# A change to a kernel

A Trainium2 kernel in raw Bass. Each change is traced through the code before it is run; then its result is given, and at the end why.

## The inputs

From the reference program:

~~~python
kernel_name = 'mk_adaln_ffn_d2_seqx_r8_970bf7'
~~~

The reference program's inputs, by name, type and shape:

~~~text
x: float32 [2, 512, 128]
cond_1024: float32 [2, 128]
itok_BxS_2_50255: int32 [2, 512]
L0_cond_weight: float32 [128, 128]
L0_ffn_w1: float32 [512, 128]
L0_ffn_conv_w: float32 [512, 1, 3]
L0_ffn_conv_b: float32 [512]
L0_ffn_w2: float32 [128, 512]
L1_cond_time_maa_k: float32 [128]
L1_cond_time_maa_r: float32 [128]
L1_cond_w_recept: float32 [128, 128]
L1_cond_w_key: float32 [16, 128, 256]
L1_cond_w_value: float32 [16, 256, 128]
L1_ffn_gamma_x: float32 [128]
L1_ffn_gamma_slot: float32 [128]
L1_ffn_slot_embeds: float32 [8, 64, 128]
L1_ffn_w1: float32 [128, 512]
L1_ffn_w2: float32 [512, 128]
~~~

## The kernel

This version passes the check below. Parts that the changes do not touch are left out, as marked.

~~~python
import concourse.bass as bass
from concourse import mybir
from contextlib import ExitStack
def adaln_ffn_depth2_kernel(
    nc: bass.Bass,
    x: bass.AP,
    cond: bass.AP,
    token_ids: bass.AP,
    l0_cond_w: bass.AP,
    l0_w1: bass.AP,
    l0_conv_w: bass.AP,
    l0_conv_b: bass.AP,
# ... lines 13 to 24 left out
):
# ... lines 26 to 31 left out
    X = mybir.AxisListType.X
    P = 128
    B, S, D = x.shape
    H = l0_w1.shape[0]
    E, _, F = w_key.shape
    NS = slot_embeds.shape[0] * slot_embeds.shape[1]
    F1 = l1_w1.shape[1]
    N = B * S
    C = max(4, N // E)
    T = N // P
    TB = S // P
    HC = H // P
    FC = F // P
    JS = NS // P
# ... lines 46 to 48 left out
    HALF = S
# ... lines 50 to 54 left out
    NL = B * (JS + TB)
    assert D == P and S == 512 and N == E * C and EPT == 2 and JS == 4 and TB == 4 and B == 2 and HC == 4
    MAGIC = 12582912.0
    NOWHERE = 4096.0
    IN_SCALE = float(D) ** -0.5
    HASH = 5099 % E
    ctx = ExitStack()
    with ctx:
        def sb(name, shape, dt=fp32):
            return ctx.enter_context(nc.sbuf_tensor(name, shape, dt))
        def sem(name):
            return ctx.enter_context(nc.semaphore(name))
        x_sb = sb("x_sb", [P, T, D])
        w0 = sb("w0", [P, D])
        w1_sb = sb("w1_sb", [P, HC, D])
        w2_sb = sb("w2_sb", [P, H])
# ... lines 71 to 80 left out
        wr = sb("wr", [P, D])
        wkey = sb("wkey", [P, E, F])
        wval = sb("wval", [P, E, FC, D])
        se = sb("se", [P, JS, D])
        v1 = sb("v1", [P, F1])
        v2 = sb("v2", [P, KF, D])
        ident = sb("ident", [P, P])
        ones = sb("ones", [P, P])
# ... lines 89 to 93 left out
        magic = sb("magic", [P, 2])
        neghalf = sb("neghalf", [P, TB])
        ys = sb("ys", [P, 2, B])
        w0sq = sb("w0sq", [P, D])
        dcol = sb("dcol", [P, 2, B])
        ddiag = sb("ddiag", [P, B, P])
        dvec = sb("dvec", [P, B, D])
        xTs = sb("xTs", [P, B, S])
        x1 = sb("x1", [P, T, D])
        xqf = sb("xqf", [P, T, D])
        xqh = sb("xqh", [P, B, S], fp32r)
        xql = sb("xql", [P, B, S], fp32r)
        stat = sb("stat", [P, 12, T])
        beta = sb("beta", [P, 8])
        w1t = sb("w1t", [P, HC, D])
        w2t = sb("w2t", [P, H])
        wq1T = sb("wq1T", [P, H], fp32r)
        wq2T = sb("wq2T", [P, HC, D], bf16)
        conv = sb("conv", [P, 2, S])
        g = sb("g", [P, B, HC, S])
        hr2 = sb("hr2", [P, 2, H])
        hq = sb("hq", [P, 2, HC, P], bf16)
        xn = sb("xn", [P, T, D])
# ... lines 117 to 119 left out
        onehot = sb("onehot", [P, T, E], bf16)
        picked = sb("picked", [P, T, E])
# ... lines 122 to 127 left out
        xT = sb("xT", [P, B, S + 1])
        xk = sb("xk", [P, 2, 2 * P])
        xr = sb("xr", [P, B, S])
        xkh = sb("xkh", [P, 2, P], fp32r)
        xkl = sb("xkl", [P, 2, P], fp32r)
        wrT = sb("wrT", [P, D])
# ... lines 134 to 138 left out
        gate = sb("gate", [P, B, S])
        dx = gate
        zraw = x1[:, :, :].rearrange("p t d -> p (t d)")
        zn = xqf
        zsq = xTs
        conv4 = [conv[:, 0, :], conv[:, 1, :], xTs[:, 0, :], xTs[:, 1, :]]
        zTh = xqh
        zTl = xql
        sen = w1t
        seT = w2t
        seTh = wq1T
        seTl = sb("seTl", [P, NS], fp32r)
        rowsum = sb("rowsum", [P, 3, NL])
        PR = NQ * QUAD * FC * C // S
        prob = hsq[:, :, :, :, :].rearrange("p q a c n -> p (q a c n)").rearrange("p (r n) -> p r n", r=PR)
        dispP = wkey[:, :, :].rearrange("p e f -> p (e f)").rearrange("p (b i n) -> p b i n", b=B, i=TB)
        combP = wval[:, :, :, :].rearrange("p e c d -> p (e c d)").rearrange("p (b j n) -> p b j n", b=B, j=JS)
        slotsT = gate
        hT = g
        proc = slotrow[:, :].rearrange("p (b j d) -> p b j d", b=B, j=JS)
# ... lines 159 to 162 left out
        def bank(k):
            return ps[:, 512 * k:512 * k + 512]
        x_in = [sem(f"x_in{b}") for b in range(B)]
        w0_in = sem("w0_in")
        w1_in = sem("w1_in")
        w2_in = sem("w2_in")
# ... lines 169 to 183 left out
        zTl_ready = sem("zTl_ready")
        zTh_ready = sem("zTh_ready")
# ... lines 186 to 195 left out
        wabs_ready = sem("wabs_ready")
        wsum_ready = sem("wsum_ready")
        beta_ready = sem("beta_ready")
        w1t_ready = sem("w1t_ready")
        w2t_ready = sem("w2t_ready")
        w1T_ready = sem("w1T_ready")
        w2T_ready = sem("w2T_ready")
        wq1_ready = sem("wq1_ready")
# ... lines 204 to 239 left out
        count_ready = sem("count_ready")
        route_ops = sem("route_ops")
# ... lines 242 to 248 left out
        sestat = sem("sestat")
        serms = sem("serms")
        sen_ready = sem("sen_ready")
# ... lines 252 to 258 left out
        hsq_ready = sem("hsq_ready")
        rlog_ready = sem("rlog_ready")
        gate_ready = sem("gate_ready")
        eo_ready = sem("eo_ready")
        eoh_ready = sem("eoh_ready")
# ... lines 264 to 269 stand in the diff
        zn_ready = sem("zn_ready")
        znT_ready = sem("znT_ready")
        zT_ready = sem("zT_ready")
        logit_ready = sem("logit_ready")
        max_ready = sem("max_ready")
# ... lines 275 to 281 left out
        slotsT_ready = sem("slotsT_ready")
# ... lines 283 to 295 left out
        TURNS = []
        for step in range(STEPS):
            if step < T:
                TURNS.append(("G", step))
            if 0 <= step - 2 < T:
# ... lines 301 to 310 stand in the diff
        def tail_bank(kind, n):
            return bank(RING[TURNS.index((kind, n))])
        def wait_tail_bank(pe, kind, n):
            at = TURNS.index((kind, n))
            earlier = [m for m in range(at) if RING[m] == RING[at]]
            if earlier:
                before, m = TURNS[earlier[-1]]
                pe.wait_ge(EMPTIED[before], m + 1)
        def mix_bank(t):
            return bank((4, 5, 7)[t % 3])[:, 0:D]
        def is_dispatch(u):
            return u % (JS + TB) < JS
        def n_dispatch(u):
            return JS * (u // (JS + TB)) + min(u % (JS + TB) + 1, JS)
        def n_combine(u):
            return u + 1 - n_dispatch(u)
        LAG = 3
        block = ctx.enter_context(nc.Block())
        @block.sync
        def _(sp):
# ... lines 331 to 333 left out
            sp.dma_start(w1_sb[:, :, :], l0_w1.rearrange("(c p) d -> p c d", p=P)).then_inc(w1_in, 16)
            sp.dma_start(w2_sb[:, :], l0_w2).then_inc(w2_in, 16)
# ... lines 336 to 339 left out
            sp.dma_start(se[:, :, :], slot_embeds.rearrange("e t d -> (e t) d").rearrange("(j p) d -> p j d", p=P))\
# ... lines 341 to 354 left out
        def _(pool):
            pool.memset(ones[:, :], 1.0).then_inc(const_ready, 1)
            pool.memset(ident[:, :], 0.0).then_inc(const_ready, 1)
            pool.memset(upper[:, :], 1.0).then_inc(const_ready, 1)
            pool.wait_ge(const_ready, 3)
            pool.affine_select(out=ident[:, :], in_=ident[:, :], compare_op=ALU.not_equal, fill=1.0,
# ... lines 361 to 366 left out
            pool.memset(magic[:, 0:1], MAGIC).then_inc(const_ready, 1)
            pool.memset(magic[:, 1:2], -MAGIC).then_inc(const_ready, 1)
            pool.memset(neghalf[:, :], -0.5).then_inc(const_ready, 1)
# ... lines 370 to 372 left out
                      allow_small_or_imprecise_dtypes=True).then_inc(const_ready, 1)
            pool.wait_ge(dcol_ready, 1)
            pool.wait_ge(const_ready, 10)
            pool.tensor_tensor(dcol[:, 1, :], dcol[:, 0, :], neghalf[:, 0:B], ALU.pow).then_inc(drms_ready, 1)
            pool.wait_ge(slot_ready, 1)
# ... lines 378 to 388 stand in the diff
                    pool.wait_ge(disp_added, j + 1)
                pool.tensor_scalar(permT[:, j, :], slotrow[:, :], slot_id[:, j:j + 1], None, ALU.is_equal)\
# ... lines 391 to 398 stand in the diff
        def _(act):
            act.dma_start(crows[:, :], cond).then_inc(cond_in, 16)
            act.dma_start(w0[:, :], l0_cond_w).then_inc(w0_in, 16)
            act.dma_start(ids[:, :], token_ids.rearrange("b (t p) -> (b t) p", p=P)).then_inc(ids_in, 16)
            act.wait_ge(const_ready, 1)
            act.activation(spare[:, 0:1], ones[:, 0:1], ACT.Silu).then_inc(table_in, 1)
            act.wait_ge(xT0_ready, 1)
            act.wait_ge(mod_ops, 2)
            act.activation(xTs[:, 0, :], bank(0), ACT.Copy, scale=ys[:, 0, 0:1]).then_inc(xTs_ready, 1)
            act.wait_ge(drow_ready, 1)
            act.activation(dvec[:, :, :].rearrange("p b d -> p (b d)"), bank(2)[:, 0:B * D], ACT.Copy)\
                .then_inc(dvec_ready, 1)
            act.wait_ge(const_ready, 9)
# ... lines 412 to 430 stand in the diff
                               bias=magic[:, 1:2]).then_inc(wq2_ready, 1)
            def slot_rows(half):
                act.wait_ge(row_ready, half + 1)
                act.activation(slotrow[:, HALF * half:HALF * half + HALF], bank(7), ACT.Copy)\
                    .then_inc(slotrow_ready, 1)
            def centre_tap(k):
# ... lines 437 to 443 left out
                act.activation(conv4[k % 4], h_bank(k), ACT.Identity, bias=cb[:, c:c + 1],
                               scale=cwb[:, c, 1:2]).then_inc(centre_ready, 1)
# ... lines 446 to 448 left out
            def round_hidden(t):
# ... lines 450 to 453 left out
                act.activation(hr2[:, t % 2, :], tail_bank("G", t), ACT.Identity, bias=magic[:, 0:1],
                               scale=stat[:, 5, t:t + 1]).then_inc(hround_ready, 1)
            def take_hidden(t):
# ... lines 457 to 459 left out
                act.activation(hq[:, t % 2, :, :], tail_bank("Q", t).rearrange("p (c n) -> p c n", c=HC),
                               ACT.Identity, bias=magic[:, 1:2]).then_inc(hq_ready, 1)
            def take_xT(q):
                b, o = q // 2, 2 * P * (q % 2)
                act.wait_ge(xnT_ready, q + 1)
                act.activation(xT[:, b, 1 + o:1 + o + 2 * P], tail_bank("N", q)[:, 0:2 * P], ACT.Copy).then_inc(xT_ready, 1)
            def take_xk_hi(t):
# ... lines 467 to 469 left out
                act.activation(xkh[:, t % 2, :], tail_bank("K", t)[:, 0:P], ACT.Copy).then_inc(xkh_ready, 1)
# ... lines 471 to 501 left out
            act.activation(dispT[:, 0:HALF], bank(0), ACT.Copy).then_inc(dispA_ready, 1)
            act.wait_ge(wrT_ready, 1)
            act.activation(wrT[:, :], bank(3)[:, 0:D], ACT.Copy).then_inc(wrTs_ready, 1)
# ... lines 505 to 511 left out
            act.activation(seT[:, :], bank(2), ACT.Copy, scale=beta[:, 3:4]).then_inc(seT_ready, 1)
            for b in range(B):
                act.wait_ge(rlog_ready, b + 1)
                act.activation(gate[:, b, :], bank(b), ACT.Sigmoid).then_inc(gate_ready, 1)
            act.activation(spare[:, 1:2], ones[:, 0:1], ACT.Exp).then_inc(table_in, 1)
            for hf in range(NH):
# ... lines 518 to 534 stand in the diff
                    act.wait_ge(probT_ready, u - PR + 1)
                act.activation(prob[:, u % PR, :], bank(u % 4), ACT.Exp, bias=rowsum[:, 0, u:u + 1],
                               accum_out=rowsum[:, 1, u:u + 1]).then_inc(exp_ready, 1)
            def take_dispP(u):
                b, j = u // (JS + TB), u % (JS + TB)
                act.wait_ge(probT_ready, u + 1)
                act.activation(dispP[:, b, :, P * j:P * j + P], bank(4 + u % 2).rearrange("p (i n) -> p i n", i=TB),
                               ACT.Copy).then_inc(dispP_ready, 1)
            for u in range(NL + LAG):
                if u == 3:
                    take_zn_hi(1)
                if u < NL:
                    exponent(u)
                if u >= LAG and is_dispatch(u - LAG):
                    take_dispP(u - LAG)
# ... lines 550 to 555 left out
        def _(dve):
# ... lines 557 to 559 left out
            dve.tensor_scalar(ys[:, 0, :], condT[:, :], IN_SCALE, None, ALU.mult).then_inc(mod_ops, 1)
            dve.wait_ge(mod_ops, 2)
            dve.tensor_tensor(ys[:, 1, :], ys[:, 0, :], ys[:, 0, :], ALU.mult).then_inc(mod_ops, 1)
            dve.wait_ge(w0_in, 16)
            dve.tensor_tensor(w0sq[:, :], w0[:, :], w0[:, :], ALU.mult).then_inc(mod_ops, 1)
# ... lines 565 to 567 left out
            dve.tensor_scalar(idi[:, 1, :], idi[:, 0, :], float(HASH), None, ALU.mult).then_inc(id_ops, 1)
            dve.wait_ge(dsum_ready, 1)
            dve.tensor_scalar(dcol[:, 0, :], bank(5)[:, 0:B], 1e-8, None, ALU.add).then_inc(dcol_ready, 1)
# ... lines 571 to 573 left out
            dve.tensor_scalar(xTs[:, 1, :], bank(1), ys[:, 0, 1:2], None, ALU.mult).then_inc(mod_ops, 1)
            dve.wait_ge(id_ops, 3)
            dve.tensor_copy(idf[:, :], idi[:, 2, :]).then_inc(id_ops, 1)
            dve.wait_ge(const_ready, 7)
            dve.wait_ge(drms_ready, 1)
# ... lines 579 to 596 stand in the diff
                dve.wait_ge(dvec_ready, 1)
                dve.tensor_tensor(x1[:, c, :], bank(3 + b).rearrange("p (t d) -> p t d", t=TB),
                                  dvec[:, b, :].unsqueeze(1).to_broadcast([P, TB, D]), ALU.mult)\
                    .then_inc(x1_ready, 1)
                dve.wait_ge(x1_ready, b + 1)
                dve.tensor_reduce(stat[:, 0, c], x1[:, c, :], X, ALU.max, apply_absolute_value=True)\
                    .then_inc(xstat, 1)
            def scale_of(b, part):
                c = slice(TB * b, TB * b + TB)
                if part == 0:
                    dve.wait_ge(xstat, 3 * b + 1)
                    dve.tensor_scalar(stat[:, 1, c], stat[:, 0, c], 1e-5, 1.0 / 127.0, ALU.max, ALU.mult)\
                        .then_inc(xstat, 1)
                else:
                    dve.wait_ge(xstat, 3 * b + 2)
                    dve.reciprocal(stat[:, 2, c], stat[:, 1, c]).then_inc(xstat, 1)
            def rescale(b):
                for t in range(TB * b, TB * b + TB):
                    if b == 0:
                        dve.wait_ge(xround, t + 1)
                    else:
                        dve.wait_ge(xround_act, t - TB + 1)
                    dve.tensor_scalar(xqf[:, t, :], xqf[:, t, :], MAGIC, stat[:, 1, t:t + 1],
                                      ALU.subtract, ALU.mult).then_inc(xq_ready, 1)
# ... lines 621 to 637 stand in the diff
                    .then_inc(xround, 1)
            rescale(0)
# ... lines 640 to 645 stand in the diff
            scale_of(1, 0)
            dve.wait_ge(route_ops, 2)
            dve.tensor_scalar(route[:, 1, :], route[:, 0, :], float(C), NOWHERE, ALU.is_gt, ALU.mult)\
                .then_inc(route_ops, 1)
# ... lines 650 to 669 stand in the diff
                dve.tensor_scalar(stat[:, 10, 0:JS], stat[:, 11, 0:JS], 1e-24, None, ALU.max).then_inc(sestat, 1)
            def columns():
                dve.wait_ge(vcols_ready, 1)
                dve.tensor_copy(xT[:, :, 0:1], condT[:, :].unsqueeze(2)).then_inc(edge_ready, 1)
                dve.tensor_scalar(beta[:, 2:3], gx[:, :], float(D) ** 0.5, None, ALU.mult).then_inc(gam_ready, 1)
                dve.tensor_scalar(beta[:, 3:4], gs[:, :], gx[:, :], float(D), ALU.mult, ALU.mult).then_inc(gam_ready, 1)
            def outer_tap(k, first):
                c, h, cv = k % HC, h_bank(k), conv4[k % 4]
                if first:
                    dve.wait_ge(centre_ready, k + 1)
                    dve.scalar_tensor_tensor(cv[:, 1:S], h[:, 0:S - 1], cwb[:, c, 0:1], cv[:, 1:S],
                                             ALU.mult, ALU.add).then_inc(taps_done, 1)
                else:
                    dve.wait_ge(taps_done, 2 * k + 1)
                    dve.scalar_tensor_tensor(cv[:, 0:S - 1], h[:, 1:S], cwb[:, c, 2:3], cv[:, 0:S - 1],
                                             ALU.mult, ALU.add).then_inc(taps_done, 1)
            def hidden_scale(t, part):
                if part == 0:
                    dve.wait_ge(gT_ready, t + 1)
                    dve.tensor_reduce(stat[:, 4, t:t + 1], tail_bank("G", t), X, ALU.max,
                                      apply_absolute_value=True).then_inc(hstat, 1)
                elif part == 1:
                    dve.wait_ge(hstat, 4 * t + 1)
                    dve.tensor_scalar(stat[:, 7, t:t + 1], stat[:, 4, t:t + 1], 1e-5, 1.0 / 127.0,
                                      ALU.max, ALU.mult).then_inc(hstat, 1)
                else:
                    dve.wait_ge(hstat, 4 * t + 2)
                    dve.reciprocal(stat[:, 5, t:t + 1], stat[:, 7, t:t + 1]).then_inc(hstat, 1)
                    dve.tensor_scalar(stat[:, 6, t:t + 1], stat[:, 7, t:t + 1], beta[:, 5:6], None, ALU.mult)\
                        .then_inc(hstat, 1)
            def residual(t):
                dve.wait_ge(o_ready, t + 1)
                dve.wait_ge(hstat, 4 * t + 4)
                dve.scalar_tensor_tensor(xn[:, t, :], tail_bank("O", t)[:, 0:D], stat[:, 6, t:t + 1], x_sb[:, t, :],
                                         ALU.mult, ALU.add).then_inc(xn_ready, 1)
            def token_shift(q):
# ... lines 706 to 710 left out
                dve.tensor_tensor(dx[:, b, o:o + 2 * P], xT[:, b, o:o + 2 * P], cur, ALU.subtract).then_inc(dx_ready, 1)
# ... lines 712 to 714 left out
                dve.scalar_tensor_tensor(xk[:, q % 2, :], dx[:, b, o:o + 2 * P], mk[:, :], cur, ALU.mult, ALU.add)\
                    .then_inc(xk_ready, 1)
            def gate_input(b):
                dve.scalar_tensor_tensor(xr[:, b, :], dx[:, b, :], mr[:, :], xT[:, b, 1:S + 1], ALU.mult, ALU.add)\
                    .then_inc(xr_ready, 1)
            def take_xk_lo(t):
                dve.wait_ge(xkh_ready, t + 1)
                dve.tensor_tensor(xkl[:, t % 2, :], tail_bank("K", t)[:, 0:P], xkh[:, t % 2, :], ALU.subtract)\
                    .then_inc(xkl_ready, 1)
            def outer_taps(k):
# ... lines 725 to 743 stand in the diff
                    hidden_scale(s, 0)
                    hidden_scale(s, 1)
                if 0 <= s - 2 < T:
                    residual(s - 2)
                if s < T:
                    hidden_scale(s, 2)
                if 0 <= s - 5 < T:
                    take_xk_lo(s - 5)
                if k < NCH:
                    outer_taps(k)
# ... lines 754 to 759 stand in the diff
                gate_input(b)
            for q in range(NQ):
                dve.wait_ge(hrel_ready, q + 1)
                dve.tensor_tensor(hsq[:, q, :, :, :].rearrange("p a c n -> p (a c n)"), hrel[:, q % 2, :],
                                  bank(4 + q), ALU.mult).then_inc(hsq_ready, 1)
# ... lines 765 to 767 left out
            dve.tensor_tensor(seTl[:, :], seT[:, :], seTh[:, :], ALU.subtract).then_inc(seT_halves, 1)
            for hf in range(NH):
                dve.wait_ge(eoh_ready, hf + 1)
                hs = slice(HALF * hf, HALF * hf + HALF)
                dve.tensor_tensor(eol[:, hs], bank(2 + hf), eoh[:, hs], ALU.subtract).then_inc(eol_ready, 1)
            def gated(b):
# ... lines 774 to 794 stand in the diff
                if u == 4:
                    take_zn_lo(1)
                if u < NL:
                    dve.wait_ge(logit_ready, u + 1)
                    dve.tensor_reduce(rowsum[:, 0, u:u + 1], bank(u % 4), X, ALU.max, negate=True)\
                        .then_inc(max_ready, 1)
                if 2 <= u < NL + 2:
                    v = u - 2
                    dve.wait_ge(exp_ready, v + 1)
                    dve.reciprocal(rowsum[:, 2, v:v + 1], rowsum[:, 1, v:v + 1]).then_inc(den_ready, 1)
                    if is_dispatch(v):
                        dve.wait_ge(den_ready, v + 1)
                        dve.tensor_scalar(prob[:, v % PR, :], prob[:, v % PR, :], rowsum[:, 2, v:v + 1], None,
                                          ALU.mult).then_inc(prob_ready, 1)
                v = u - LAG
                if v >= 0 and not is_dispatch(v):
                    b, i = v // (JS + TB), v % (JS + TB) - JS
# ... lines 812 to 818 stand in the diff
                dve.wait_ge(down_ready, b + 1)
                dve.tensor_copy(proc[:, b, :, :], bank(6).rearrange("p (j d) -> p j d", j=JS)).then_inc(proc_ready, 1)
                for i in range(TB):
                    t = TB * b + i
                    u = (JS + TB) * b + JS + i
                    dve.wait_ge(mix_ready, t + 1)
                    dve.wait_ge(den_ready, u + 1)
                    dve.scalar_tensor_tensor(res[:, t, :], mix_bank(t), rowsum[:, 2, u:u + 1],
                                             xn[:, t, :], ALU.mult, ALU.add).then_inc(res_ready, 1)
        @block.tensor
        def _(pe):
            mm = nc.tensor.matmul
            turn = nc.tensor.transpose
            pe.wait_ge(const_ready, 6)
            pe.wait_ge(cond_in, 16)
            turn(bank(6)[:, 0:B], crows[:, :], ident[0:B, 0:B]).then_inc(condT_ready, 1)
            for b in range(B):
                pe.wait_ge(x_in[b], 16)
                for i in range(TB):
                    last = turn(bank(b)[:, P * i:P * i + P], x_sb[:, TB * b + i, :], ident[:, :])
                last.then_inc(xT0_ready, 1)
            pe.wait_ge(mod_ops, 4)
            mm(bank(5)[:, 0:B], w0sq[:, :], ys[:, 1, :], start=True, stop=True).then_inc(dsum_ready, 1)
            def modulated(b):
# ... lines 843 to 846 left out
                for i in range(TB):
                    last = mm(bank(3 + b)[:, D * i:D * i + D], xTs[:, b, P * i:P * i + P], w0[:, :],
                              start=True, stop=True)
                last.then_inc(modl_ready, 1)
            modulated(0)
            pe.wait_ge(id_ops, 4)
            turn(bank(7)[:, 0:T], idf[:, :], ident[0:T, 0:T]).then_inc(ecolT_ready, 1)
# ... lines 854 to 862 stand in the diff
            mm(cnt, upper[:, :], oh, start=True, stop=False)
            for k in range(1, T):
                last = mm(cnt[:, E * k:T * E], onesb[:, :], oh[:, 0:(T - k) * E], start=False, stop=(k == T - 1))
            last.then_inc(count_ready, 1)
            def turn_xq(b):
                pe.wait_ge(xq_ready, TB * (b + 1))
                for i in range(TB):
                    last = turn(bank((0, 4)[b])[:, P * i:P * i + P], xqf[:, TB * b + i, :], ident[:, :])
                last.then_inc(xqT_ready, 1)
            turn_xq(0)
            pe.wait_ge(w1t_ready, 2)
# ... lines 874 to 879 stand in the diff
            def turn_w2():
                pe.wait_ge(w2t_ready, 2)
                for c in range(HC):
                    last = turn(bank(6)[:, P * c:P * c + P], w2t[:, P * c:P * c + P], ident[:, :])
                last.then_inc(w2T_ready, 1)
            def slot_rows(half):
# ... lines 886 to 890 left out
                mm(bank(7), ones[:, :], diag[:, TB * half:TB * half + TB, :].rearrange("p t n -> p (t n)"),
                   start=True, stop=True).then_inc(row_ready, 1)
            def hidden(k):
                b, c = k // HC, k % HC
                if k == 0:
                    pe.wait_ge(wq1_ready, 1)
# ... lines 897 to 901 left out
                mm(h_bank(k), wq1T[:, P * c:P * c + P], xqh[:, b, :], start=True, stop=False)
                mm(h_bank(k), wq1T[:, P * c:P * c + P], xql[:, b, :], start=False, stop=True)\
                    .then_inc(h_ready, 1)
            def turn_g(t):
                b, i = t // TB, t % TB
                pe.wait_ge(g_ready, HC * (b + 1))
                if t == 0:
                    pe.wait_ge(slotrow_ready, NH)
                    pe.wait_ge(vcols_ready, 1)
                wait_tail_bank(pe, "G", t)
                for c in range(HC):
                    last = turn(tail_bank("G", t)[:, P * c:P * c + P], g[:, b, c, P * i:P * i + P], ident[:, :])
                last.then_inc(gT_ready, 1)
            def turn_hq(t):
                pe.wait_ge(hround_ready, t + 1)
                wait_tail_bank(pe, "Q", t)
                for c in range(HC):
                    last = turn(tail_bank("Q", t)[:, P * c:P * c + P], hr2[:, t % 2, P * c:P * c + P],
                                ident[:, :])
                last.then_inc(hqT_ready, 1)
            def down0(t):
# ... lines 923 to 926 left out
                for c in range(HC):
                    last = mm(tail_bank("O", t)[:, 0:D], hq[:, t % 2, c, :], wq2T[:, c, :], start=(c == 0), stop=(c == HC - 1))
                last.then_inc(o_ready, 1)
            def turn_xn(q):
                pe.wait_ge(xn_ready, 2 * (q + 1))
                wait_tail_bank(pe, "N", q)
                for i in range(2):
                    last = turn(tail_bank("N", q)[:, P * i:P * (1 + i)], xn[:, 2 * q + i, :], ident[:, :])
                last.then_inc(xnT_ready, 1)
            def turn_xk(t):
                pe.wait_ge(xk_ready, t // 2 + 1)
                wait_tail_bank(pe, "K", t)
                turn(tail_bank("K", t)[:, 0:P], xk[:, (t // 2) % 2, P * (t % 2):P * (t % 2) + P], ident[:, :])\
                    .then_inc(xkT_ready, 1)
            def dispatch(t):
                pe.wait_ge(perm_ready, t + 1)
                pe.wait_ge(xkl_ready, t + 1)
                for half in range(NH):
                    pm = one_hot(t)[:, HALF * half:HALF * half + HALF]
                    mm(bank(half), xkh[:, t % 2, :], pm, start=(t == 0), stop=False)
                for half in range(NH):
                    pm = one_hot(t)[:, HALF * half:HALF * half + HALF]
                    last = mm(bank(half), xkl[:, t % 2, :], pm, start=False, stop=(t == T - 1))
# ... lines 950 to 980 stand in the diff
            last.then_inc(senT_ready, 1)
            pe.wait_ge(wr_in, 16)
            turn(bank(3)[:, 0:D], wr[:, :], ident[:, :]).then_inc(wrT_ready, 1)
            pe.wait_ge(key_in, 16)
            pe.wait_ge(hq_ready, T)
            for q in range(NQ):
# ... lines 987 to 990 left out
                for a in range(QUAD):
                    e = QUAD * q + a
                    for c in range(FC):
                        o = (FC * a + c) * C
                        last = mm(bank(4 + q)[:, o:o + C], wkey[:, e, P * c:P * c + P], dispT[:, C * e:C * e + C],
# ... lines 996 to 1000 left out
            for b in range(B):
                mm(bank(b), wrT[:, :], xr[:, b, :], start=True, stop=True).then_inc(rlog_ready, 1)
            pe.wait_ge(val_in, 16)
            pe.wait_ge(seT_ready, 1)
            for j in range(J):
                for a in range(EPT):
                    e = EPT * j + a
                    pe.wait_ge(hsq_ready, e // QUAD + 1)
                    eo = bank(2 + j // TB)[C * a:C * a + C, D * (j % TB):D * (j % TB) + D]
                    for c in range(FC):
                        last = mm(eo, hsq[:, e // QUAD, e % QUAD, c, :], wval[:, e, c, :],
# ... lines 1012 to 1015 left out
            pe.wait_ge(hsq_ready, NQ)
            def turn_zraw(b):
                pe.wait_ge(z_ready, b + 1)
                for i in range(TB):
# ... lines 1020 to 1042 stand in the diff
                if is_dispatch(u):
                    o = P * k
                    (wh, wl), (mh, ml) = (seTh[:, o:o + P], seTl[:, o:o + P]), (zTh[:, b, :], zTl[:, b, :])
                else:
# ... lines 1047 to 1054 stand in the diff
                    pe.wait_ge(prob_ready, n_dispatch(u))
                if u >= 2:
                    if is_dispatch(u - 2):
                        pe.wait_ge(dispP_ready, n_dispatch(u - 2))
                    else:
                        pe.wait_ge(combP_ready, n_combine(u - 2))
                for i in range(4):
                    last = turn(bank(4 + u % 2)[:, P * i:P * i + P], prob[:, u % PR, P * i:P * i + P], ident[:, :])
                last.then_inc(probT_ready, 1)
# ... lines 1064 to 1074 stand in the diff
                pe.wait_ge(slotsT_ready, b + 1)
                for k in range(KF):
                    n = KF * b + k
                    if n >= 4:
                        pe.wait_ge(hT_ready, n - 3)
                    mm(bank(n % 4), v1[:, P * k:P * k + P], slotsT[:, b, :], start=True, stop=True)\
                        .then_inc(up_ready, 1)
            def down1(b):
                pe.wait_ge(hT_ready, KF * (b + 1))
                if b == 0:
                    pe.wait_ge(slotsT_ready, B)
                else:
                    pe.wait_ge(proc_ready, b)
                for j in range(JS):
                    for k in range(KF):
                        last = mm(bank(6)[:, D * j:D * j + D], hT[:, b, k, P * j:P * j + P], v2[:, k, :],
                                  start=(k == 0), stop=(k == KF - 1))
                last.then_inc(down_ready, 1)
            def combine(b):
                pe.wait_ge(proc_ready, b + 1)
                pe.wait_ge(combP_ready, TB * (b + 1))
                for i in range(TB):
                    t = TB * b + i
                    if t >= 3:
                        pe.wait_ge(res_ready, t - 2)
                    for j in range(JS):
# ... lines 1101 to 1108 stand in the diff
                    logits(u)
                if u >= LAG:
                    turn_prob(u - LAG)
                if u == 2:
# ... lines 1113 to 1121 stand in the diff
            down1(1)
            combine(1)
_INS = ['x', 'cond_1024', 'itok_BxS_2_50255', 'L0_cond_weight', 'L0_ffn_w1', 'L0_ffn_conv_w', 'L0_ffn_conv_b',
        'L0_ffn_w2', 'L1_cond_time_maa_k', 'L1_cond_time_maa_r', 'L1_cond_w_recept', 'L1_cond_w_key',
        'L1_cond_w_value', 'L1_ffn_gamma_x', 'L1_ffn_gamma_slot', 'L1_ffn_slot_embeds', 'L1_ffn_w1', 'L1_ffn_w2']
_OUTS = [((2, 512, 128), 'float32')]
def kernel(**inputs):
# ... lines 1129 to 1134 left out
    for name in _INS:
        a = _np.ascontiguousarray(inputs[name])
        arrays[f"in_{name}_dram"] = a
        args.append(nc.dram_tensor(f"in_{name}_dram", a.shape, _mybir.dt.from_np(a.dtype), kind="ExternalInput").ap())
    for i, (shape, dtype) in enumerate(_OUTS):
        dt = _mybir.dt.from_np(_np.dtype(dtype))
        args.append(nc.dram_tensor(f"out_{i}_dram", shape, dt, kind="ExternalOutput").ap())
# ... lines 1142 to 1145 left out
~~~

## The check

Each version is built for the chip and then run in the instruction-level simulator with its race detector on. The run must end, and the outputs must be finite and agree with the reference within bounds. A version can fail by a data race, a semaphore race, a deadlock, NaN or inf, wrong values, a read of memory that it has not written, or a refusal by the build. The simulator fills memory that was never written with NaN and refuses most reads of bytes that still belong to an earlier tile.

## Change 1, to the kernel above

~~~diff
--- before.py
+++ after.py
@@ -264,6 +264,7 @@
         eol_ready = sem("eol_ready")
         y_ready = sem("y_ready")
         z_ready = sem("z_ready")
+        zsq_ready = sem("zsq_ready")
         zsum_ready = sem("zsum_ready")
         zclip_ready = sem("zclip_ready")
         zrms_ready = sem("zrms_ready")
@@ -301,10 +302,12 @@
                 TURNS.append(("O", step - 2))
             if 0 <= step - 1 < T:
                 TURNS.append(("Q", step - 1))
-            if 0 <= step - 5 < T:
+            if 0 <= step - 5 < T and step % 2 == 0:
                 TURNS.append(("K", step - 5))
             if lag_of_pair(step) is not None:
                 TURNS.append(("N", lag_of_pair(step)))
+            if 0 <= step - 5 < T and step % 2 == 1:
+                TURNS.append(("K", step - 5))
         EMPTIED = {"G": hround_ready, "Q": hq_ready, "O": xn_ready, "N": xT_ready, "K": xkl_ready}
         FOUR = TURNS.index(("G", 4))
         RING = [4 + n % 4 if n < FOUR else (2, 3, 4, 5, 6, 7)[(n - FOUR) % 6] for n in range(len(TURNS))]
@@ -378,11 +381,11 @@
             pool.wait_ge(const_ready, NCONST)
             pool.tensor_tensor(diag[:, :, :], ident[:, :].unsqueeze(1).to_broadcast([P, T, P]),
                                route[:, 3, :].unsqueeze(2).to_broadcast([P, T, P]), ALU.mult).then_inc(diag_ready, 1)
-            pool.wait_ge(sestat, 2)
-            pool.tensor_tensor(rowsum[:, 2, 0:JS], stat[:, 10, 0:JS], neghalf[:, 0:JS], ALU.pow).then_inc(serms, 1)
             for t in range(T):
                 pool.tensor_scalar(one_hot(t), iota_s[:, :], route[:, 3, t:t + 1], None, ALU.is_equal)\
                     .then_inc(perm_ready, 1)
+            pool.wait_ge(sestat, 2)
+            pool.tensor_tensor(rowsum[:, 2, 0:JS], stat[:, 10, 0:JS], neghalf[:, 0:JS], ALU.pow).then_inc(serms, 1)
             pool.wait_ge(slotrow_ready, NH)
             for j in range(J):
                 if j >= NP:
@@ -391,8 +394,6 @@
                     .then_inc(permT_ready, 1)
             for b in range(B):
                 c = slice(TB * b, TB * b + TB)
-                pool.wait_ge(zsum_ready, TB * (b + 1))
-                pool.tensor_scalar(stat[:, 8, c], stat[:, 0, c], 1e-24, None, ALU.max).then_inc(zclip_ready, 1)
                 pool.wait_ge(zclip_ready, b + 1)
                 pool.tensor_tensor(stat[:, 9, c], stat[:, 8, c], neghalf[:, :], ALU.pow).then_inc(zrms_ready, 1)
         @block.scalar
@@ -412,19 +413,17 @@
             act.wait_ge(beta_ready, 2)
             act.activation(w1t[:, :, :].rearrange("p c d -> p (c d)"), w1_sb[:, :, :].rearrange("p c d -> p (c d)"),
                            ACT.Identity, bias=magic[:, 0:1], scale=beta[:, 6:7]).then_inc(w1t_ready, 1)
-            act.wait_ge(w2_in, 16)
-            act.activation(w2t[:, :], w2_sb[:, :], ACT.Identity, bias=magic[:, 0:1], scale=beta[:, 7:8])\
-                .then_inc(w2t_ready, 1)
             def take_xq_hi(b):
                 act.wait_ge(xqT_ready, b + 1)
                 act.activation(xqh[:, b, :], bank((0, 4)[b]), ACT.Copy).then_inc(xqh_ready, 1)
-            act.wait_ge(w1T_ready, 1)
-            act.activation(wq1T[:, :], bank(5), ACT.Identity, bias=magic[:, 1:2]).then_inc(wq1_ready, 1)
             take_xq_hi(0)
             for t in range(TB, T):
                 act.wait_ge(xstat, 6)
                 act.activation(xqf[:, t, :], x1[:, t, :], ACT.Identity, bias=magic[:, 0:1],
                                scale=stat[:, 2, t:t + 1]).then_inc(xround_act, 1)
+            act.wait_ge(beta_ready, 4)
+            act.activation(w2t[:, :], w2_sb[:, :], ACT.Identity, bias=magic[:, 0:1], scale=beta[:, 7:8])\
+                .then_inc(w2t_ready, 1)
             def take_w2():
                 act.wait_ge(w2T_ready, 1)
                 act.activation(wq2T[:, :, :], bank(6).rearrange("p (c d) -> p c d", c=HC), ACT.Identity,
@@ -518,17 +517,14 @@
                 act.wait_ge(eo_ready, hf + 1)
                 act.activation(eoh[:, HALF * hf:HALF * hf + HALF], bank(2 + hf), ACT.Copy).then_inc(eoh_ready, 1)
             def z_squares(b):
-                act.wait_ge(zT_ready, b + 1)
-                for i in range(TB):
-                    t = TB * b + i
-                    act.activation(zsq[:, b, P * i:P * i + P], bank(6 + b)[:, P * i:P * i + P], ACT.Square,
-                                   accum_out=stat[:, 0, t:t + 1]).then_inc(zsum_ready, 1)
+                act.wait_ge(z_ready, b + 1)
+                act.activation(zsq[:, b, :], zraw[:, S * b:S * b + S], ACT.Square).then_inc(zsq_ready, 1)
             def take_zn_hi(b):
                 act.wait_ge(znT_ready, b + 1)
-                act.activation(zTh[:, b, :], bank(6 + b), ACT.Copy).then_inc(zTh_ready, 1)
+                act.activation(zTh[:, b, :], bank((3, 7)[b]), ACT.Copy).then_inc(zTh_ready, 1)
             z_squares(0)
+            z_squares(1)
             take_zn_hi(0)
-            z_squares(1)
             def exponent(u):
                 act.wait_ge(max_ready, u + 1)
                 if u >= PR:
@@ -579,18 +575,15 @@
             for b in range(B):
                 dve.tensor_scalar(ddiag[:, b, :], ident[:, :], dcol[:, 1, b:b + 1], None, ALU.mult)\
                     .then_inc(ddiag_ready, 1)
+            dve.wait_ge(w1_in, 16)
+            dve.tensor_reduce(beta[:, 0:1], w1_sb[:, :, :].rearrange("p c d -> p (c d)"), X, ALU.add,
+                              apply_absolute_value=True).then_inc(wabs_ready, 1)
             dve.wait_ge(ecolT_ready, 1)
             dve.tensor_copy(ecol[:, :], bank(7)[:, 0:T]).then_inc(ecol_ready, 1)
             dve.wait_ge(ecol_ready, 1)
             dve.tensor_tensor(onehot[:, :, :], ecol[:, :].unsqueeze(2).to_broadcast([P, T, E]),
                               iota_e[:, :].unsqueeze(1).to_broadcast([P, T, E]), ALU.is_equal)\
                 .then_inc(onehot_ready, 1)
-            dve.wait_ge(w1_in, 16)
-            dve.tensor_reduce(beta[:, 0:1], w1_sb[:, :, :].rearrange("p c d -> p (c d)"), X, ALU.add,
-                              apply_absolute_value=True).then_inc(wabs_ready, 1)
-            dve.wait_ge(w2_in, 16)
-            dve.tensor_reduce(beta[:, 1:2], w2_sb[:, :], X, ALU.add, apply_absolute_value=True)\
-                .then_inc(wabs_ready, 1)
             def demodulate(b):
                 c = slice(TB * b, TB * b + TB)
                 dve.wait_ge(modl_ready, b + 1)
@@ -621,17 +614,16 @@
             def take_xq_lo(b):
                 dve.wait_ge(xqh_ready, b + 1)
                 dve.tensor_tensor(xql[:, b, :], bank((0, 4)[b]), xqh[:, b, :], ALU.subtract).then_inc(xql_ready, 1)
+            def weight_scale(n):
+                dve.wait_ge(wsum_ready, n + 1)
+                dve.tensor_scalar(beta[:, 4 + n:5 + n], bank(6)[:, 0:1], 1.0 / (H * D), 1e-5, ALU.mult, ALU.max)\
+                    .then_inc(beta_ready, 1)
+                dve.wait_ge(beta_ready, 2 * n + 1)
+                dve.reciprocal(beta[:, 6 + n:7 + n], beta[:, 4 + n:5 + n]).then_inc(beta_ready, 1)
             demodulate(0)
-            dve.wait_ge(wsum_ready, 1)
-            dve.tensor_scalar(beta[:, 4:6], bank(6)[:, 0:2], 1.0 / (H * D), 1e-5, ALU.mult, ALU.max)\
-                .then_inc(beta_ready, 1)
+            weight_scale(0)
             scale_of(0, 0)
-            dve.wait_ge(beta_ready, 1)
-            dve.reciprocal(beta[:, 6:8], beta[:, 4:6]).then_inc(beta_ready, 1)
             scale_of(0, 1)
-            dve.wait_ge(count_ready, 1)
-            dve.tensor_tensor(picked[:, :, :], bank(7)[:, P:2 * P].rearrange("p (t e) -> p t e", t=T),
-                              onehot[:, :, :], ALU.mult).then_inc(route_ops, 1)
             dve.wait_ge(xstat, 3)
             for t in range(TB):
                 dve.tensor_scalar(xqf[:, t, :], x1[:, t, :], stat[:, 2, t:t + 1], MAGIC, ALU.mult, ALU.add)\
@@ -640,6 +632,15 @@
             dve.wait_ge(w1t_ready, 1)
             w1tf = w1t[:, :, :].rearrange("p c d -> p (c d)")
             dve.tensor_scalar(w1tf, w1tf, MAGIC + 1.0, MAGIC - 1.0, ALU.min, ALU.max).then_inc(w1t_ready, 1)
+            dve.wait_ge(w2_in, 16)
+            dve.tensor_reduce(beta[:, 1:2], w2_sb[:, :], X, ALU.add, apply_absolute_value=True)\
+                .then_inc(wabs_ready, 1)
+            dve.wait_ge(w1T_ready, 1)
+            dve.tensor_scalar(wq1T[:, :], bank(5), MAGIC, None, ALU.subtract).then_inc(wq1_ready, 1)
+            take_xq_lo(0)
+            dve.wait_ge(count_ready, 1)
+            dve.tensor_tensor(picked[:, :, :], bank(7)[:, P:2 * P].rearrange("p (t e) -> p t e", t=T),
+                              onehot[:, :, :], ALU.mult).then_inc(route_ops, 1)
             demodulate(1)
             dve.wait_ge(route_ops, 1)
             dve.tensor_reduce(route[:, 0, :], picked[:, :, :], X, ALU.add).then_inc(route_ops, 1)
@@ -650,20 +651,19 @@
             scale_of(1, 1)
             dve.scalar_tensor_tensor(route[:, 2, :], ecol[:, :], float(C), route[:, 0, :], ALU.mult, ALU.add)\
                 .then_inc(route_ops, 1)
-            take_xq_lo(0)
+            weight_scale(1)
             dve.wait_ge(route_ops, 4)
             dve.scalar_tensor_tensor(route[:, 3, :], route[:, 1, :], -1.0, route[:, 2, :], ALU.add, ALU.add)\
                 .then_inc(slot_ready, 1)
-            dve.wait_ge(w2t_ready, 1)
-            dve.tensor_scalar(w2t[:, :], w2t[:, :], MAGIC + 1.0, MAGIC - 1.0, ALU.min, ALU.max).then_inc(w2t_ready, 1)
             dve.wait_ge(conv_in, 16)
             dve.tensor_scalar(cwb[:, :, :], cw[:, :, :], beta[:, 4:5], None, ALU.mult).then_inc(cwb_ready, 1)
             dve.wait_ge(vecT_ready, 1)
             dve.tensor_copy(vcols[:, :], bank(7)[:, 2 * P:2 * P + HC + 4]).then_inc(vcols_ready, 1)
             def slot_norms():
                 dve.wait_ge(se_in, 16)
+                dve.wait_ge(w1T_ready, 1)
                 for j in range(JS):
-                    sq = dve.scalar_tensor_tensor(xn[:, j, :], se[:, j, :], 1.0, se[:, j, :], ALU.mult, ALU.mult,
+                    sq = dve.scalar_tensor_tensor(sen[:, j, :], se[:, j, :], 1.0, se[:, j, :], ALU.mult, ALU.mult,
                                                   accum_out=stat[:, 11, j:j + 1])
                 sq.then_inc(sestat, 1)
                 dve.wait_ge(sestat, 1)
@@ -725,19 +725,15 @@
                 outer_tap(k, True)
                 outer_tap(k, False)
             outer_taps(0)
+            dve.wait_ge(w2t_ready, 1)
+            dve.tensor_scalar(w2t[:, :], w2t[:, :], MAGIC + 1.0, MAGIC - 1.0, ALU.min, ALU.max).then_inc(w2t_ready, 1)
             rescale(1)
             outer_taps(1)
-            slot_norms()
+            take_xq_lo(1)
             outer_taps(2)
-            take_xq_lo(1)
             outer_taps(3)
             columns()
             outer_taps(4)
-            dve.wait_ge(serms, 1)
-            dve.wait_ge(w1T_ready, 1)
-            for j in range(JS):
-                dve.tensor_scalar(sen[:, j, :], se[:, j, :], rowsum[:, 2, j:j + 1], None, ALU.mult)\
-                    .then_inc(sen_ready, 1)
             for s in range(STEPS):
                 k = HC + 1 + s
                 if s < T:
@@ -754,6 +750,13 @@
                 q = lag_of_pair(s)
                 if q is not None:
                     token_shift(q)
+                if s == 3:
+                    slot_norms()
+                if s == T + 1:
+                    dve.wait_ge(serms, 1)
+                    for j in range(JS):
+                        dve.tensor_scalar(sen[:, j, :], se[:, j, :], rowsum[:, 2, j:j + 1], None, ALU.mult)\
+                            .then_inc(sen_ready, 1)
             dve.wait_ge(disp_added, T)
             dve.tensor_copy(dispT[:, HALF:N], bank(1)).then_inc(dispV_ready, 1)
             for b in range(B):
@@ -774,21 +777,28 @@
                 dve.wait_ge(y_ready, b + 1)
                 dve.wait_ge(gate_ready, b + 1)
                 dve.tensor_tensor(zraw[:, S * b:S * b + S], bank(4 + b), gate[:, b, :], ALU.mult).then_inc(z_ready, 1)
+            def clip_norm(b):
+                dve.wait_ge(zsum_ready, b + 1)
+                dve.tensor_scalar(stat[:, 8, TB * b:TB * b + TB], bank(4 + b)[:, 0:TB], 1e-24, None, ALU.max)\
+                    .then_inc(zclip_ready, 1)
             def normalise(b):
+                dve.wait_ge(zT_ready, b + 1)
                 dve.wait_ge(zrms_ready, b + 1)
                 for t in range(TB * b, TB * b + TB):
                     dve.tensor_scalar(zn[:, t, :], bank(6 + b)[:, P * (t % TB):P * (t % TB) + P],
                                       stat[:, 9, t:t + 1], None, ALU.mult).then_inc(zn_ready, 1)
             def take_zn_lo(b):
                 dve.wait_ge(zTh_ready, b + 1)
-                dve.tensor_tensor(zTl[:, b, :], bank(6 + b), zTh[:, b, :], ALU.subtract).then_inc(zTl_ready, 1)
+                dve.tensor_tensor(zTl[:, b, :], bank((3, 7)[b]), zTh[:, b, :], ALU.subtract).then_inc(zTl_ready, 1)
             gated(0)
+            clip_norm(0)
+            gated(1)
             normalise(0)
-            gated(1)
+            clip_norm(1)
             take_zn_lo(0)
             def take_slots(b):
                 dve.wait_ge(slots_ready, b + 1)
-                dve.tensor_scalar(slotsT[:, b, :], bank(6), beta[:, 2:3], None, ALU.mult).then_inc(slotsT_ready, 1)
+                dve.tensor_scalar(slotsT[:, b, :], bank(6 + b), beta[:, 2:3], None, ALU.mult).then_inc(slotsT_ready, 1)
             for u in range(NL + LAG):
                 if u == 2:
                     normalise(1)
@@ -812,7 +822,7 @@
                     dve.wait_ge(probT_ready, v + 1)
                     dve.tensor_copy(combP[:, b, :, P * i:P * i + P],
                                     bank(4 + v % 2).rearrange("p (j n) -> p j n", j=JS)).then_inc(combP_ready, 1)
-                if u == 2 * (JS + TB) - 1:
+                if u == 2 * (JS + TB) - 2:
                     take_slots(0)
             take_slots(1)
             for b in range(B):
@@ -854,9 +864,13 @@
             pe.wait_ge(ddiag_ready, B)
             mm(bank(2)[:, 0:B * D], ones[:, :], ddiag[:, :, :].rearrange("p b n -> p (b n)"),
                start=True, stop=True).then_inc(drow_ready, 1)
+            def weight_sum(n):
+                pe.wait_ge(wabs_ready, n + 1)
+                if n:
+                    pe.wait_ge(beta_ready, n)
+                mm(bank(6)[:, 0:1], ones[:, :], beta[:, n:n + 1], start=True, stop=True).then_inc(wsum_ready, 1)
+            weight_sum(0)
             modulated(1)
-            pe.wait_ge(wabs_ready, 2)
-            mm(bank(6)[:, 0:2], ones[:, :], beta[:, 0:2], start=True, stop=True).then_inc(wsum_ready, 1)
             pe.wait_ge(onehot_ready, 1)
             cnt = bank(7)[:, P:2 * P]
             oh = onehot[:, :, :].rearrange("p t e -> p (t e)")
@@ -874,6 +888,7 @@
             for c in range(HC):
                 last = turn(bank(5)[:, P * c:P * c + P], w1t[:, c, :], ident[:, :])
             last.then_inc(w1T_ready, 1)
+            weight_sum(1)
             pe.wait_ge(vec_in, 16 * 5)
             pe.wait_ge(route_ops, 1)
             turn(bank(7)[:, 2 * P:2 * P + HC + 4], vrows[:, :], ident[0:HC + 4, 0:HC + 4]).then_inc(vecT_ready, 1)
@@ -950,31 +965,34 @@
                 last.then_inc(disp_added, 1)
             hidden(0)
             hidden(1)
-            turn_w2()
             hidden(2)
             hidden(3)
+            turn_w2()
             turn_xq(1)
             slot_rows(0)
             hidden(4)
             slot_rows(1)
+            turn_g(0)
             hidden(5)
             hidden(6)
             for s in range(STEPS):
                 if HC + 3 + s < NCH:
                     hidden(HC + 3 + s)
-                if s < T:
+                if 1 <= s < T:
                     turn_g(s)
                 if 0 <= s - 2 < T:
                     down0(s - 2)
                 if 0 <= s - 1 < T:
                     turn_hq(s - 1)
-                if 0 <= s - 5 < T:
+                if 0 <= s - 5 < T and s % 2 == 0:
                     turn_xk(s - 5)
                 q = lag_of_pair(s)
                 if q is not None:
                     turn_xn(q)
                 if 0 <= s - 6 < T:
                     dispatch(s - 6)
+                if 0 <= s - 5 < T and s % 2 == 1:
+                    turn_xk(s - 5)
             pe.wait_ge(sen_ready, JS)
             for j in range(JS):
                 last = turn(bank(2)[:, P * j:P * j + P], sen[:, j, :], ident[:, :])
@@ -1020,23 +1038,30 @@
                     o = S * b + P * i
                     last = turn(bank(6 + b)[:, P * i:P * i + P], zraw[:, o:o + P], ident[:, :])
                 last.then_inc(zT_ready, 1)
+            def z_sums(b):
+                pe.wait_ge(zsq_ready, b + 1)
+                for i in range(TB):
+                    last = mm(bank(4 + b)[:, i:i + 1], zsq[:, b, P * i:P * i + P], ones[:, 0:1], start=True, stop=True)
+                last.then_inc(zsum_ready, 1)
             for b in range(B):
                 for j in range(J):
                     pe.wait_ge(eol_ready, j // TB + 1)
                     w = permT[:, j, S * b:S * b + S]
                     mm(bank(4 + b), eoh[:, D * j:D * j + D], w, start=(j == 0), stop=False)
                     last = mm(bank(4 + b), eol[:, D * j:D * j + D], w, start=False, stop=(j == J - 1))
+                    if b == 1 and j == 1:
+                        turn_zraw(0)
                     if b == 1 and j == 2:
-                        turn_zraw(0)
+                        z_sums(0)
                 last.then_inc(y_ready, 1)
             def turn_z(b):
-                pe.wait_ge(zn_ready, TB * (b + 1))
                 for i in range(TB):
-                    last = turn(bank(6 + b)[:, P * i:P * i + P], zn[:, TB * b + i, :], ident[:, :])
+                    pe.wait_ge(zn_ready, TB * b + i + 1 if b == 0 else TB * (b + 1))
+                    last = turn(bank((3, 7)[b])[:, P * i:P * i + P], zn[:, TB * b + i, :], ident[:, :])
                 last.then_inc(znT_ready, 1)
             def logits(u):
                 b, k = u // (JS + TB), u % (JS + TB)
-                pe.wait_ge(zTl_ready, b + 1)
+                pe.wait_ge(zTh_ready, b + 1)
                 pe.wait_ge(seT_halves, 2)
                 if u >= 4:
                     pe.wait_ge(exp_ready, u - 3)
@@ -1047,8 +1072,13 @@
                     o = P * (k - JS)
                     (wh, wl), (mh, ml) = (zTh[:, b, o:o + P], zTl[:, b, o:o + P]), (seTh[:, :], seTl[:, :])
                 mm(bank(u % 4), wh, mh, start=True, stop=False)
-                mm(bank(u % 4), wh, ml, start=False, stop=False)
-                mm(bank(u % 4), wl, mh, start=False, stop=True).then_inc(logit_ready, 1)
+                if is_dispatch(u):
+                    mm(bank(u % 4), wl, mh, start=False, stop=False)
+                    pe.wait_ge(zTl_ready, b + 1)
+                    mm(bank(u % 4), wh, ml, start=False, stop=True).then_inc(logit_ready, 1)
+                else:
+                    mm(bank(u % 4), wh, ml, start=False, stop=False)
+                    mm(bank(u % 4), wl, mh, start=False, stop=True).then_inc(logit_ready, 1)
             def turn_prob(u):
                 pe.wait_ge(exp_ready, u + 1)
                 if is_dispatch(u):
@@ -1064,11 +1094,8 @@
             def slots(b, i):
                 if i == 0:
                     pe.wait_ge(dispP_ready, JS * (b + 1))
-                    if b == 0:
-                        pe.wait_ge(zTl_ready, B)
-                    else:
-                        pe.wait_ge(slotsT_ready, b)
-                last = mm(bank(6), zn[:, TB * b + i, :], dispP[:, b, i, :], start=(i == 0), stop=(i == TB - 1))
+                    pe.wait_ge(zn_ready if b == 0 else zTl_ready, (T, B)[b])
+                last = mm(bank(6 + b), zn[:, TB * b + i, :], dispP[:, b, i, :], start=(i == 0), stop=(i == TB - 1))
                 if i == TB - 1:
                     last.then_inc(slots_ready, 1)
             def up1(b):
@@ -1101,8 +1128,9 @@
                         last = mm(mix_bank(t), combP[:, b, j, P * i:P * i + P], proc[:, b, j, :],
                                   start=(j == 0), stop=(j == JS - 1))
                     last.then_inc(mix_ready, 1)
+            z_sums(1)
+            turn_zraw(1)
             turn_z(0)
-            turn_zraw(1)
             pe.wait_ge(v_in, 32)
             for u in range(NL + LAG):
                 if u < NL:
@@ -1113,9 +1141,9 @@
                     turn_z(1)
                 if JS + TB < u <= JS + TB + TB:
                     slots(0, u - JS - TB - 1)
+                if u >= NL + LAG - TB:
+                    slots(1, u - (NL + LAG - TB))
             up1(0)
-            for i in range(TB):
-                slots(1, i)
             up1(1)
             down1(0)
             combine(0)
~~~

### Trace

1. Hunks in order.
- Semaphore `zsq_ready` added.
- `TURNS` puts K before N on even steps and after N on odd ones.
- Pool moves the `serms` pow behind the `one_hot` loop and drops its clip of `stat[:, 8]`.
- ACT moves `w2t` later and gives `wq1T` to DVE. `z_squares` reads SBUF `zraw`, and `take_zn_hi` reads bank 3 or 7.
- DVE: the w1 sum is earlier and the w2 sum later. `weight_scale(n)` replaces the joint scale; `picked`, `take_xq_lo`, `slot_norms` and `sen` move; `clip_norm` is new; `take_slots` reads bank 6+b.
- PE: `weight_sum(n)` in bank 6, `turn_w2` after `hidden(3)`, `turn_g(0)` before `hidden(5)`, K reordered, `z_sums`, `turn_z` to bank 3 or 7, `logits` reordered, `slots(1, i)` inside the loop in bank 7.

2. Weight scales. DVE increments `beta_ready` to 1 and 2 for n=0, and to 3 and 4 for n=1, waiting for `2 * n + 1` between the two. ACT reads beta 6 after 2 and beta 7 after 4. `weight_sum(1)` rewrites bank 6 column 0; is the old sum read by then? `pe.wait_ge(beta_ready, n)` with n=1 follows the only read. ACT lost its `w2_in` wait. Its new wait of 4 follows DVE's `w2_in` wait through `wabs_ready`, PE and `wsum_ready`, so the load is ordered.

3. Early cycle check. DVE passes the w1 sum, ecol and `demodulate(0)`, then `wsum_ready` 1, which PE posts before `modulated(1)`. Next come round, rescale and the `w1t` clip (ACT after beta 2), then the w2 sum. PE passes `turn_xq(0)`, the w1 turns and `weight_sum(1)`. DVE takes `w1T_ready`, `xqh_ready` 1 and `count_ready`, all issued earlier by PE or ACT. PE's `route_ops` 1 wait for the vector turn is met by `picked`. `xstat` reaches 6 for ACT after `scale_of(1, 1)`. No cycle in the printed part.

4. `wq1T` is now `bank(5) - MAGIC` on DVE: one PSUM input, fp32r output in SBUF, the same form as `xql`. The value is exactly -1, 0 or 1. PE still waits on `wq1_ready` before `hidden(0)`, so later users of bank 5 are ordered.

5. `w2t`. DVE's clip now follows `outer_taps(0)`, and PE's `turn_w2` follows `hidden(3)`. ACT must issue `centre_tap(0)` before `take_w2`; that call order is in left-out lines. Similarly `take_xq_lo(1)` before `outer_taps(2)` needs `take_xq_hi(1)` early on ACT, and `turn_g(0)` before `hidden(5)` needs the fourth g before ACT asks for the sixth centre tap. Nothing printed contradicts these; they remain open.

6. Does `turn_g(0)` overwrite bank 4 (`turn_xq(1)`) too early? `hidden(4)` stands before it and consumes `xqh[:, 1]` and `xql[:, 1]`; its own waits are left out. `turn_g(0)` also waits for `slotrow_ready` NH and `vcols_ready`. `slot_rows(0)` overwrites bank 7 with the vector columns. PE has passed `turn_xq(1)`, whose `xq_ready` 8 comes from `rescale(1)`, behind the vcols copy on DVE. That one is ordered.

7. Ring. At step 7, PE runs G7, O5, Q6, N if due, dispatch(1), K2; `TURNS` lists G, O, Q, N, K. At step 8 it runs G of none, O6, Q7, K3, then N if due, as listed. Each reuse is six turns back, in an earlier step, and its emptying is issued by DVE or ACT for that earlier step. `dispatch(s-6)` needs `take_xk_lo(s-6)`, DVE step s-1. `FOUR` is unchanged, since K starts at step 5.

8. `slot_norms` at s=3 writes `sen`, which is `w1t`. The added `dve.wait_ge(w1T_ready, 1)` covers PE's reads. Scratch `xn`, live by then, is no longer touched. Pool reaches `sestat` 2 after all eight one-hots, so dispatch is not starved. DVE at s = T+1 = 9 waits for `serms`; `STEPS` must reach 14 for `dispatch(7)`, so `sen` is issued, and PE's `sen_ready` 4 is met.

9. Norm sums. `zraw` is [D, token]. `zsq` block i as stationary with `ones[:, 0:1]` gives [token, 1] in bank 4+b column i: the layout that `stat[:, 8]` needs. Each column is its own single start/stop group, so bit clearing harms nothing (the Trainium skill's PSUM page: clearing affects bits, not data). The y data in bank 4+b was read before `z_ready`, which precedes `zsq_ready`. `zsum_ready` is now 1 per b, matching `b + 1`.
Cycle test: DVE `clip_norm(0)` needs `z_sums(0)`, placed at b=1, j=2, needing only `zsq_ready` 1. Then `gated(1)`, ACT `z_squares(1)`, PE `z_sums(1)`, `clip_norm(1)`: all ordered forward.
Pool reads only SBUF `stat`; the PSUM read is on DVE, which fits the page's rule for GpSimd.

10. Bank 3 holds turned zn of batch 0. eo's bank 3 was drained by `eol_ready` 2. `logits(3)` overwrites it; `logits(0)` already waited for `zTh_ready` 1 and `zTl_ready` 1. Bank 7: `turn_z(1)` overwrites raw z only after `zn_ready` 8, that is after `normalise(1)`. Bank 6 is only read while bank 3 is written, so per-tile waits 1..4 suffice.

11. `logits`: for u=0 `wl, mh` uses only seTl and zTh, then the zTl wait, then `wh, ml` stops. Combine u=4 has no own zTl wait, but u=0 on the same queue had it; u=12 follows u=8 with value 2. Bank 5: `turn_prob(1)` needs `exp_ready` 2, after `max_ready` 2, after `clip_norm(1)`.

12. Slots. `slots(0)` at u=9..12 waits dispP 4 and `zn_ready` 8: bank 6 is free. `slots(1)` at u=15..18 waits dispP 8; the last dispatch prob, 11, was turned at u=14, and ACT takes it in its u=14 trip after `exponent(14)`, fed by `logits(14)`. `zTl_ready` 2 frees bank 7. DVE `take_slots(0)` at u=14 needs PE u=12 only. `down1(0)` waits `slotsT_ready` 2, freeing 6 and 7 and, through DVE order, banks 4 and 5 for `mix_bank`.

13. Weighing: every printed bank handover and count closes. The riskiest new access is `slots(1, i)` in bank 7, closed by `pe.wait_ge(zn_ready if b == 0 else zTl_ready, (T, B)[b])`. The remaining risk is a deadlock from ACT's unseen call order in step 5. The forecast is a pass.

Verdict before the run: it passes the check (chance of passing: 76 in 100).

### Result

The version passed the check.

## Why change 1 passed

A near version deadlocked:

~~~text
DeadlockException: Deadlock detected!
simulate(): machine quiescent with 54 timeline(s) still parked — deadlock:
  core 0 I-123: parked on SemWait { wait: SyncWait { sync_type: semaphore, id: 205, ant_name: Some("zclip_ready"), wait_mode: sem_ge_imm, wait_value: Some(2), wait_reg: None }, receive_overhead_ns: 35 }
  core 0 I-1326: parked on SemWait { wait: SyncWait { sync_type: semaphore, id: 203, ant_name: Some("zsq_ready"), wait_mode: sem_ge_imm, wait_value: Some(2), wait_reg: None }, receive_overhead_ns: 29 }
[cut]
~~~

From that version to this one:

~~~diff
--- before.py
+++ after.py
@@ -524,6 +524,6 @@
                 act.activation(zTh[:, b, :], bank((3, 7)[b]), ACT.Copy).then_inc(zTh_ready, 1)
             z_squares(0)
+            z_squares(1)
             take_zn_hi(0)
-            z_squares(1)
             def exponent(u):
                 act.wait_ge(max_ready, u + 1)
~~~

The easiest place to break is the order of two blocking calls on the scalar queue. PE runs `z_sums(1)`, then `turn_zraw(1)`, then `turn_z(0)`. `z_sums(1)` waits for `zsq_ready` 2, and only `turn_z(0)` raises `znT_ready` to 1. ACT must therefore issue `z_squares(1)` before `take_zn_hi(0)`, whose first line is `act.wait_ge(znT_ready, b + 1)`. This version does so.

`z_squares(1)` needs only `z_ready` 2. DVE gives that in `gated(1)`, after `clip_norm(0)`, which needs only `z_sums(0)`; that call needs `zsq_ready` 1. The chain runs forward.

The near version put `take_zn_hi(0)` first. ACT then waited for `znT_ready` 1 while PE waited for `zsq_ready` 2. Its message names the wait on `zsq_ready` with value 2, and a wait on `zclip_ready` with value 2, which is Pool's. That one is downstream: `clip_norm(1)` needs the sums of `z_sums(1)`. ACT's own wait is not in the printed part of the message and follows from the code.

The kernel before the change had ACT's near order safely, because PE ran `turn_z(0)` before `turn_zraw(1)` and no PE wait on squares existed. The deciding rule, from the code, is that each queue's blocking waits must be satisfiable from work that does not itself stand behind them, on the same queue or through another queue's wait.

The trace in hindsight. The forecast was right. Step 9 decided it, but thinly: it lists "ACT `z_squares(1)`, PE `z_sums(1)`, `clip_norm(1)`: all ordered forward" without setting `take_zn_hi(0)` and `turn_z(0)` beside them, the order that the near version broke. Step 13 named `slots(1, i)` as the riskiest access instead.

Step 7 is false where it says "Each reuse is six turns back": `RING` uses `4 + n % 4` below `FOUR`, so those reuses are four turns back. `wait_tail_bank` looks up the last earlier turn on the same bank, so it covers every reuse, however many turns back.

Step 5 rested on left-out lines, the ACT order of `take_w2`, the second `take_xq_hi` and the centre taps. Step 6 left the waits of `hidden(4)` unseen. The simulated pass settles that these do not deadlock or race there; a chip run was not run.

To carry over. When a change adds a PE step that consumes an ACT result ahead of an older PE step that feeds another ACT call, check that ACT issues the producer of the first before its wait for the second.
